# A change to a kernel

A Trainium2 kernel in raw Bass. Each change is traced through the code before it is run; then its result is given, and at the end why.

## The inputs

From the reference program:

~~~python
kernel_name = 'mk_adj_resnorm_d2_adj_r2_372e08'
_drawn_inputs = setup_inputs
def setup_inputs(seed: int=0):
    np.random.seed(seed)
    _w = jnp.asarray
    def _rec_inputs():
        import jax
        import jax.numpy as jnp
        _gk = jax.random.key(seed)
        x = -0.0004776 + 1.001 * jax.random.normal(jax.random.fold_in(_gk, 1), (1354, 512), jnp.float32)
        _a = jax.random.bernoulli(jax.random.fold_in(_gk, 2), 0.0118168, (1354, 1354))
        _a = jnp.logical_or(_a, jnp.eye(1354, dtype=bool))
        _af = _a.astype(jnp.float32)
        adj = _af
        return (x, adj)
    x, adj = _rec_inputs()
    def _L0_gnn_setup():
        import jax, jax.numpy as jnp
        import numpy as np
        N, H, E, HEADS = (1500, 512, 10000, 8)
        DK = H // HEADS
        key = jax.random.key(seed)
        k1, k2, k3, k4 = jax.random.split(key, 4)
        inst_feature = jax.random.normal(k1, (N, H), dtype=jnp.float32)
        rel_pair_index = jax.random.randint(k2, (E, 2), 0, N, dtype=jnp.int64)
        agg = jnp.zeros((N, N), dtype=jnp.float32)
        agg = agg.at[rel_pair_index[:, 0], rel_pair_index[:, 1]].set(1.0)
        agg = agg.at[jnp.arange(N), jnp.arange(N)].set(1.0)
        std = float(np.sqrt(2.0 / (H + DK)))
        Wq = jax.random.normal(k3, (H, H), dtype=jnp.float32) * std
        Wk = jax.random.normal(k4, (H, H), dtype=jnp.float32) * std
        bq = jnp.zeros((H,), dtype=jnp.float32)
        bk = jnp.zeros((H,), dtype=jnp.float32)
        return {'inst_feature': inst_feature, 'aggregator_matrix': agg, 'rel_pair_index': rel_pair_index, 'Wq': Wq, 'bq': bq, 'Wk': Wk, 'bk': bk}
    _L0_gnn_all = _L0_gnn_setup()
    _L0_gnn_in = {k: v for k, v in _L0_gnn_all.items() if k in ('rel_pair_index', 'Wq', 'bq', 'Wk', 'bk')}
    del _L0_gnn_all
    def _L1_gnn_setup():
        import jax, jax.numpy as jnp
        import numpy as np
        N = 4096
        D = 512
        def adjacent_mat(adj):
            adj = adj + jnp.eye(adj.shape[0], dtype=adj.dtype)
            deg = jnp.sum(adj, axis=1)
            dinv = jnp.where(deg > 0, deg ** (-0.5), 0.0).astype(adj.dtype)
            return dinv[:, None] * adj * dinv[None, :]
        key = jax.random.key(seed)
        k1, k2 = jax.random.split(key)
        x = jax.random.normal(k1, (N, D), dtype=jnp.float32)
        Coefficient2 = 1e-08 * jnp.ones((N, N), dtype=jnp.float32)
        A = jax.random.uniform(k2, (N, N), dtype=jnp.float32)
        return {'x': x, 'Coefficient2': Coefficient2, 'A': A}
    _L1_gnn_all = _L1_gnn_setup()
    _L1_gnn_in = {k: v for k, v in _L1_gnn_all.items() if k in ()}
    del _L1_gnn_all
    return {'x': x, 'adj': adj, 'L0_gnn_rel_pair_index': _L0_gnn_in['rel_pair_index'], 'L0_gnn_Wq': _L0_gnn_in['Wq'], 'L0_gnn_bq': _L0_gnn_in['bq'], 'L0_gnn_Wk': _L0_gnn_in['Wk'], 'L0_gnn_bk': _L0_gnn_in['bk']}
def setup_inputs(seed=0):
    import zlib
    import numpy as np
    out = dict(_drawn_inputs(seed))
    spreads = {'L0_gnn_bq': (0.0, 0.8), 'L0_gnn_bk': (0.0, 0.8)}
    factors = {'L0_gnn_Wq': 4.81, 'L0_gnn_Wk': 4.595}
    for name, (base, spread) in spreads.items():
        noise = np.random.default_rng([zlib.crc32(name.encode()), seed]).standard_normal(out[name].shape)
        drawn = base * np.exp(spread * noise) if base else spread * noise
        out[name] = jnp.asarray(drawn.astype(out[name].dtype))
    for name, factor in factors.items():
        out[name] = (out[name] * factor).astype(out[name].dtype)
    return out
~~~

## The kernel

This version passes the check below. Parts that the changes do not touch are left out, as marked.

~~~python
import concourse.bass as bass
from concourse import mybir
from concourse.alu_op_type import AluOpType as ALU
from contextlib import ExitStack
import numpy as np
ACT = mybir.ActivationFunctionType
AX = mybir.AxisListType
f32, bf16, f16, i32 = mybir.dt.float32, mybir.dt.bfloat16, mybir.dt.float16, mybir.dt.int32
P = 128
N, H = 1354, 512
HEADS = 8
DK = H // HEADS
E = 10000
C = -(-N // P)
NP = C * P
TAIL = N - (C - 1) * P
EC = -(-E // P)
EFULL = E // EC
EREST = E - EFULL * EC
HC = H // P
STAGES = 3
DIAG = 1e-7
EPS = 1e-5
E_ZERO = float(np.exp(-DIAG))
FAR = 1e30
XS, ZS = 2048.0, 64.0
EXPONENT = 0x7F800000
TOP = 127 + 14 + 127
GROUP_A = list(range(0, 6))
GROUP_B = list(range(6, C))
X_LOADS = [(0, 3), (3, 7), (7, C)]
BLOCK = 16
ECP = -(-EC // BLOCK) * BLOCK
HU = H + 3
PARTS = [(0, 6), (6, 9), (9, C)]
AHEAD = list(range(0, 5))
BESIDE = list(range(5, C))
BEFORE_LOOP1B, IN_LOOP2, IN_LOOP3, IN_LOOP4 = 1, 2, 1, 1
ROWS_V = (1, 3, 5)
ROWS_S = tuple(r for r in range(C) if r not in ROWS_V)
SUB, OBJ, USED, SUB1, KEY = range(5)
EX_S, EX_0, EX_D, EX_ONE, EX_FIRST, EX_N = 0, HEADS, 2 * HEADS, 3 * HEADS, 3 * HEADS + 1, 3 * HEADS + 2
class Steps:
    def __init__(self, eng, sem, base=0, by=1):
        self.eng, self.sem, self.base, self.by, self.n = eng, sem, base, by, 0
    def __call__(self, instruction):
        instruction.then_inc(self.sem, self.by)
        self.n += self.by
        self.eng.wait_ge(self.sem, self.base + self.n)
PACK_STEPS, SCORE_STEPS, LOOP2_STEPS, ROW_STEPS, LOOP3_STEPS, SUM_STEPS = 5, 3, 12, 12, 17, 3
LOOP4_STEPS, TOTAL_STEPS = 18, 2
def build(nc, x, adj, adj_t, pairs, wq_t, bq, wk_t, bk, out):
    ctx = ExitStack()
    with ctx:
        ctx.enter_context(nc.allow_non_contiguous_dma(reason="the adjacency's diagonal"))
        def sb(name, shape, dt):
            return ctx.enter_context(nc.sbuf_tensor(name, shape, dt))
        def sem(name):
            return ctx.enter_context(nc.semaphore(name))
        at = sb("at", [P, C, NP], f16)
        bm = sb("bm", [P, C, NP], f16)
        xs = sb("xs", [P, C, H], f32)
        u = sb("u", [P, C, HU], f32)
        terms = sb("terms", [P, 2, C, H], f16)
        work = sb("work", [P, ECP * P], f16)
        stage = sb("stage", [P, STAGES * NP], f32)
        gath = sb("gath", [P, 2, H], f32)
        gath_u = sb("gath_u", [P, HU], f32)
        gath_t = sb("gath_t", [P, 2, HC, P], f32)
        biases = sb("biases", [1, 2, H], f32)
# ... lines 71 to 80 left out
        row_x = words[:, 18 * P + 3 * H:18 * P + 4 * H]
        row_x0 = words[:, 18 * P + 4 * H:18 * P + 5 * H]
        stg = stage[:, :].rearrange("p (s n) -> p s n", s=STAGES)
        w_sb = stage[:, 0:2 * HC * H].rearrange("p (w c n) -> p w c n", w=2, c=HC)
        pair_rows = stage[:, 0:2 * N].rearrange("p (w n) -> p w n", w=2)
        bm_e = stage[:, 2 * N:2 * N + NP // 2].bitcast(f16)
        node_row = stage[:, 2 * N + NP // 2:2 * N + NP].bitcast(f16)
        ident = sb("ident", [P, P], f32)
        ident16 = sb("ident16", [P, P], f16)
        ones = sb("ones", [P, P], f32)
        ones16 = sb("ones16", [P, P], f16)
        above16 = sb("above16", [P, P], f16)
        slot_row = sb("slot_row", [P, P], f16)
        slot_id = sb("slot_id", [P, EC], f32)
        raw = sb("raw", [P, EC, 2], i32)
        pf = sb("pf", [P, EC, 2], f32)
        pg = sb("pg", [P, EC, 2], f32)
        ok = sb("ok", [P, EC], f32)
        ok2 = sb("ok2", [P, EC], f32)
        at_idx = sb("at_idx", [P, EC], i32)
        kept = sb("kept", [P, EC], f32)
        code = sb("code", [P, EC, 3], f16)
        rank = sb("rank", [P, EC], f32)
        onecol = sb("onecol", [P, EC], f32)
        total16 = sb("total16", [P, 1], f16)
        base = sb("base", [P, 2], f32)
        count_i = sb("count_i", [P, 2], i32)
        tiles_i = sb("tiles_i", [P, 1], i32)
        slots = sb("slots", [P, EC, 5], f32)
        scores = sb("scores", [P, EC, HEADS], f32)
        exps = sb("exps", [P, EC, EX_N], f32)
        so = sb("so", [P, 5], f32)
        so_i = sb("so_i", [P, 2], i32)
        other = sb("other", [P, 2], f32)
        ahead = sb("ahead", [P, 1], f32)
        earlier = sb("earlier", [P, 4], f32)
        slot_col = sb("slot_col", [P, P], f32)
        same = sb("same", [P, P], f32)
        same_row = sb("same_row", [P, P], f32)
        same_key = sb("same_key", [P, P], f32)
        s8 = sb("s8", [P, HEADS], f32)
        s_other = sb("s_other", [P, HEADS], f32)
        m8 = sb("m8", [P, HEADS], f32)
        m_new = sb("m_new", [P, HEADS], f32)
        ex = sb("ex", [P, EX_N], f32)
        ex_other = sb("ex_other", [P, EX_N], f32)
        z_sum = sb("z_sum", [P, EX_N], f32)
        zz = sb("zz", [P, HEADS], f32)
        shares = sb("shares", [P, 3, HEADS], f32)
        wcd = sb("wcd", [P, 3], f32)
        coef = sb("coef", [P, 5], f32)
        change = sb("change", [P, EC, 1], f32)
        spot = sb("spot", [P, 3], f32)
        spot_i = sb("spot_i", [P, 1], i32)
        one_z = sb("one_z", [P, C], f32)
        ratio = sb("ratio", [P, C], f32)
        a_ii = sb("a_ii", [P, C], f32)
        row_a = sb("row_a", [P, C], f32)
        col_a = sb("col_a", [P, C], f32)
        squares = sb("squares", [P, 2, C], f32)
        roots = sb("roots", [P, 2, C], f32)
        inverse = sb("inverse", [P, 2, C], f32)
        dinv_x = sb("dinv_x", [P, C], f32)
        dinv_z = sb("dinv_z", [P, C], f32)
        peak = sb("peak", [P, 5], f32)
        peak_i = sb("peak_i", [1, 4], i32)
        scale = sb("scale", [P, 2], f32)
        stats = sb("stats", [P, C, 6], f32)
# ... lines 149 to 154 left out
        ps = ctx.enter_context(nc.psum_tensor("ps", [P, 8, 512], f32))
        u_rows = nc.dram_tensor("u_rows", [N, HU], f32).ap()
        x1_rows = nc.dram_tensor("x1_rows", [N + P, H], f32).ap()
        v_rows = nc.dram_tensor("v_rows", [EC * P, H], f32).ap()
# ... lines 159 to 168 left out
        pool_step = sem("pool_step")
        pool_passed = sem("pool_passed")
        idx_ready = sem("idx_ready")
        kept_in = sem("kept_in")
# ... lines 173 to 192 left out
        u_stored = sem("u_stored")
        nodes_ready = sem("nodes_ready")
        x1_stored = sem("x1_stored")
        l1_step = sem("l1_step")
        score_step = sem("score_step")
        l1_onehot = sem("l1_onehot")
        l1_packed = sem("l1_packed")
        l1_slots = sem("l1_slots")
        idx_taken = sem("idx_taken")
        l1_sub = sem("l1_sub")
        l1_obj = sem("l1_obj")
# ... lines 204 to 238 left out
        l4_x1 = sem("l4_x1")
        l4_x0 = sem("l4_x0")
        l4_bm = sem("l4_bm")
        l4_dz = sem("l4_dz")
        l4_done = sem("l4_done")
# ... lines 244 to 268 left out
        x_rows = x[0:(C - 1) * P, :].rearrange("(c p) d -> p c d", p=P)
        adj_flat = adj_t.rearrange("a b -> (a b)").rearrange("(n o) -> n o", o=1)
        def ax_bank(i):
            return i if i < 8 else i - 3
        def rows_cast(eng, r):
            if r in ROWS_V:
                eng.wait_ge(rows_v, ROWS_V.index(r) + 1)
            else:
                eng.wait_ge(rows_s, ROWS_S.index(r) + 1)
        def loop_tiles(eng):
            eng.wait_ge(tiles_ready, 1)
            return eng.value_load(tiles_i[0:1, 0:1], min_val=1, max_val=EC)
        block = ctx.enter_context(nc.Block())
        @block.sync
        def _(sp):
# ... lines 284 to 292 left out
            for k in range(C):
# ... lines 294 to 296 left out
                rows = P if k < C - 1 else TAIL
                sp.dma_start(stg[0:rows, k % STAGES, 0:N], adj_t[k * P:k * P + rows, :]).then_inc(stage_in[k % STAGES], 16)
            sp.dma_start(a_ii[:, 0:C - 1].rearrange("p (c o) -> p c o", o=1), bass.AP(tensor=adj_t.tensor, offset=0, ap=[[N + 1, P], [P * (N + 1), C - 1], [1, 1]])).then_inc(aii_in, 16)
            sp.dma_start(a_ii[0:TAIL, C - 1:C],
                         bass.AP(tensor=adj_t.tensor, offset=(C - 1) * P * (N + 1), ap=[[N + 1, TAIL], [1, 1]])).then_inc(aii_in, 16)
            sp.dma_start(biases[0:1, 0, :], bq.rearrange("(o n) -> o n", o=1)).then_inc(bias_in, 16)
            sp.dma_start(biases[0:1, 1, :], bk.rearrange("(o n) -> o n", o=1)).then_inc(bias_in, 16)
            for r in range(C):
# ... lines 305 to 310 left out
                rows = P if r < C - 1 else TAIL
                sp.dma_start(stg[0:rows, n % STAGES, 0:N], adj[r * P:r * P + rows, :]).then_inc(stage_in[n % STAGES], 16)
            sp.wait_ge(rows_s, len(ROWS_S))
            sp.wait_ge(rows_v, len(ROWS_V))
            sp.dma_start(w_sb[:, 0, :, :], wq_t.rearrange("(c p) n -> p c n", p=P)).then_inc(w_in, 16)
            sp.dma_start(w_sb[:, 1, :, :], wk_t.rearrange("(c p) n -> p c n", p=P)).then_inc(w_in, 16)
            for m, (lo, hi) in enumerate(PARTS):
# ... lines 318 to 321 left out
                for i in range(lo, hi):
                    rows = P if i < C - 1 else TAIL
                    sp.wait_ge(x1_ready, i + 1)
                    sp.dma_start(x1_rows[i * P:i * P + rows, :], xs[0:rows, i, :]).then_inc(x1_stored, 16)
            tiles = loop_tiles(sp)
            sp.wait_ge(x1_fixed, tiles * 16)
            sp.sem_inc(s_passed, 1)
            sp.wait_ge(xt_lo, C)
            for i in range(C):
                rows = P if i < C - 1 else TAIL
                sp.dma_start(xs[0:rows, i, :], x1_rows[i * P:i * P + rows, :]).then_inc(x1_in, 16)
            for i in range(C):
                rows = P if i < C - 1 else TAIL
                sp.wait_ge(scaled, i + 1)
                sp.dma_start(out[i * P:i * P + rows, :], xs[0:rows, i, :]).then_inc(out_done, 16)
            sp.wait_ge(out_done, 16 * C)
        @block.gpsimd
        def _(pool):
            step = Steps(pool, pool_step)
            for t in (ident, ident16, above16):
                v = 1.0 if t is above16 else 0.0
                pool.memset(t[:, :], v).then_inc(pool_step, 1)
                step.n += 1
            pool.wait_ge(pool_step, step.n)
            for t in (ident, ident16):
                pool.affine_select(out=t[:, :], in_=t[:, :], compare_op=ALU.not_equal, fill=1.0, base=0,
                                   pattern=[[-1, P]], channel_multiplier=1).then_inc(consts, 1)
            pool.affine_select(out=above16[:, :], in_=above16[:, :], compare_op=ALU.is_gt, fill=0.0, base=0,
                               pattern=[[1, P]], channel_multiplier=-1).then_inc(consts, 1)
            imp = dict(allow_small_or_imprecise_dtypes=True)
            pool.iota(slot_row[:, :], pattern=[[1, P]], base=1, channel_multiplier=0, **imp).then_inc(consts, 1)
            pool.iota(slot_id[:, :], pattern=[[P, EC]], base=0, channel_multiplier=1, **imp).then_inc(consts, 1)
            pool.iota(slot_col[:, :], pattern=[[1, P]], base=0, channel_multiplier=0, **imp).then_inc(consts, 1)
            pool.wait_ge(idx_ready, 1)
            for c in range(EC):
                pool.indirect_dma_start(out=kept[:, c:c + 1], out_offset=None, in_=adj_flat,
                                        in_offset=bass.IndirectOffsetOnAxis(ap=at_idx[:, c:c + 1], axis=0)).then_inc(kept_in, 16)
            def pool_wait(signal, value):
                pool.wait_ge(signal, value)
                pool.sem_inc(pool_passed, 1)
            tiles = loop_tiles(pool)
            def take_indices(t, n):
                pool.tensor_copy(so_i[:, :], slots[:, bass.ds(t, 1), 0:2].rearrange("p o f -> p (o f)")).then_inc(idx_taken, 1)
                pool_wait(idx_taken, n)
            def gather_x(w, done):
                pool.indirect_dma_start(out=gath[:, w, :], out_offset=None, in_=x,
                                        in_offset=bass.IndirectOffsetOnAxis(ap=so_i[:, w:w + 1], axis=0)).then_inc(done, 16)
            with pool.Fori(0, tiles) as t:
                pool_wait(l1_slots, t + 1)
                take_indices(t, t + 1)
                gather_x(1, l1_obj)
                gather_x(0, l1_sub)
                pool_wait(l1_tile, t + 2)
            pool.wait_ge(u_stored, 16 * C)
            pool.sem_inc(pool_passed, 1)
            with pool.Fori(0, tiles) as t:
                take_indices(t, tiles + t + 1)
                pool.indirect_dma_start(out=gath_u[:, :], out_offset=None, in_=u_rows,
                                        in_offset=bass.IndirectOffsetOnAxis(ap=so_i[:, 0:1], axis=0)).then_inc(l3_u, 16)
                gather_x(1, l3_obj)
                gather_x(0, l3_sub)
                pool_wait(l3_tile, t + 1)
                pool.dma_start(v_rows[bass.ts(t, P), :], prod).then_inc(v_stored, 16)
                pool_wait(v_stored, t * 16 + 16)
                pool.sem_inc(prod_free, 1)
            pool.iota(node_row, pattern=[[1, NP]], base=0, channel_multiplier=0, **imp).then_inc(nodes_ready, 1)
            pool.wait_ge(x1_stored, 16 * C)
            pool.sem_inc(pool_passed, 1)
            with pool.Fori(0, tiles) as t:
                pool_wait(l4_tile, t + 1)
                take_indices(t, tiles * 2 + t + 1)
                pool.indirect_dma_start(out=row_x0, out_offset=None, in_=x1_rows[0:N, :],
                                        in_offset=bass.IndirectOffsetOnAxis(ap=so_i[:, 0:1], axis=0)).then_inc(l4_x0, 16)
                for w, matrix in ((0, adj), (1, adj_t)):
                    pool.indirect_dma_start(out=pair_rows[:, w, :], out_offset=None, in_=matrix,
                                            in_offset=bass.IndirectOffsetOnAxis(ap=so_i[:, 0:1], axis=0)).then_inc(l4_bm, 16)
                with pool.Fori(0, tiles) as o:
                    pool.dma_start(v_other, v_rows[bass.ts(o, P), :]).then_inc(l4_v, 16)
                    pool_wait(l4_sum, t * tiles + o + 1)
                pool_wait(l4_x0, t * 16 + 16)
                pool_wait(l4_x1, t + 1)
                pool.indirect_dma_start(out=x1_rows, out_offset=bass.IndirectOffsetOnAxis(ap=spot_i[:, 0:1], axis=0),
                                        in_=row_x, in_offset=None).then_inc(x1_fixed, 16)
                pool_wait(x1_fixed, t * 16 + 16)
                pool.sem_inc(row_free, 1)
        @block.scalar
        def _(act):
            act.wait_ge(scale_ready, 1)
            for k in range(C):
                act.activation(terms[:, 0, k, :], xs[:, k, :], ACT.Copy, scale=scale[:, 0:1]).then_inc(x_hi, 1)
                if k % 2 == 0:
                    act.wait_ge(stage_in[k % STAGES], 16 * (k // STAGES + 1))
                    rows = P if k < C - 1 else TAIL
                    if k == C - 1:
                        act.wait_ge(pads, 11)
                    act.activation(at[0:rows, k, 0:N], stg[0:rows, k % STAGES, 0:N], ACT.Copy,
                                   accum_out=col_a[0:rows, k:k + 1]).then_inc(at_even, 1)
            def ax_evacuate(i, bank):
                act.wait_ge(ax_done, i + 1)
                act.activation(u[:, i, 0:H], ps[:, bank, :], ACT.Copy, scale=scale[:, 1:2]).then_inc(ax_out, 1)
            def adj_rows(r):
                n = C + r
                rows = P if r < C - 1 else TAIL
                act.wait_ge(stage_in[n % STAGES], 16 * (n // STAGES + 1))
                act.activation(bm[0:rows, r, 0:N], stg[0:rows, n % STAGES, 0:N], ACT.Copy,
                               accum_out=row_a[0:rows, r:r + 1]).then_inc(rows_s, 1)
            for r in (0, 2, 4):
                adj_rows(r)
            for i in GROUP_A:
                ax_evacuate(i, i)
            def roots_of(m):
                lo, hi = PARTS[m]
                act.wait_ge(var0, m + 1)
                act.activation(roots[:, :, lo:hi], squares[:, :, lo:hi], ACT.Sqrt).then_inc(std0, 1)
            def dense_norm(m):
                act.wait_ge(nmr_ready, m + 1)
                for i in range(*PARTS[m]):
                    act.activation(xs[:, i, :], xs[:, i, :], ACT.Identity, scale=inverse[:, 0, i:i + 1],
                                   bias=nmr[:, i:i + 1]).then_inc(x1_ready, 1)
            def high_terms(m):
                act.wait_ge(x1_ready, PARTS[m][1])
                for i in range(*PARTS[m]):
                    act.activation(terms[:, 0, i, :], xs[:, i, :], ACT.Copy, scale=dinv_x[:, i:i + 1]).then_inc(xt_hi, 1)
# ... lines 445 to 463 left out
            def bx_evacuate(i):
                act.wait_ge(bx_done, i + 1)
                act.activation(u[:, i, 0:H], ps[:, i % 5, :], ACT.Copy).then_inc(bx_out, 1)
# ... lines 467 to 482 left out
            act.activation(warm[:, :], warm[:, :], ACT.Sqrt).then_inc(warmed, 1)
            for i in BESIDE[:-IN_LOOP4]:
                bx_evacuate(i)
            with act.Fori(0, tiles) as t:
                act.wait_ge(l4_var, t + 1)
                act.activation(coef[:, 4:5], coef[:, 3:4], ACT.Sqrt, bias=eps_c[:, 0:1]).then_inc(l4_root, 1)
                with act.If(t < 1):
                    for i in BESIDE[-IN_LOOP4:]:
                        bx_evacuate(i)
            for i in range(C):
# ... lines 493 to 498 left out
        def _(pe):
            def together_step(k, first, last, bank_free, ready, matrix, done, chunks=GROUP_A):
                ready(k)
                for i in chunks:
                    if first:
                        bank_free(i)
                    for s in range(2):
                        m = pe.matmul(ps[:, i, :], matrix[:, k, i * P:(i + 1) * P], terms[:, s, k, :],
                                      start=first and s == 0, stop=last and s == 1)
                    if last:
                        m.then_inc(done, 1)
            def in_turn(first, last, bank_free, bank_of, matrix, done):
                def one_chunk(i):
                    bank_free(i)
                    for k in range(C):
                        for s in range(2):
                            m = pe.matmul(ps[:, bass.ds(bank_of(i), 1), :].rearrange("p o d -> p (o d)"),
                                          matrix[:, k, bass.ts(i, P)], terms[:, s, k, :],
                                          start=(k == 0 and s == 0), stop=(k == C - 1 and s == 1))
                    m.then_inc(done, 1)
                if last - first == 1:
                    one_chunk(first)
                else:
                    with pe.Fori(first, last) as i:
                        one_chunk(i)
            pe.wait_ge(consts, 6)
            pe.wait_ge(peak_found, 1)
            pe.transpose(ps[0:1, 7, 0:P], peak[:, 0:1], ident[:, :]).then_inc(peak_row, 1)
            pe.wait_ge(pads, 11)
            pe.wait_ge(scale_found, 1)
            pe.matmul(ps[:, 7, P:P + 2], ones[0:1, :], peak_i[0:1, 2:4].bitcast(f32), start=True, stop=True).then_inc(scale_row, 1)
            for k in range(C):
                pe.wait_ge(at_odd if k % 2 else at_even, k // 2 + 1)
                together_step(k, k == 0, k == C - 1, lambda i: None, lambda k: pe.wait_ge(x_lo, k + 1), at, ax_done)
            in_turn(6, 8, lambda i: None, lambda i: i, at, ax_done)
            in_turn(8, C, lambda i: pe.wait_ge(ax_out, i - 2), lambda i: i - 3, at, ax_done)
            pe.wait_ge(ax_out, 5)
            def bx_step(k):
                together_step(k, k == 0, k == C - 1, lambda i: None, lambda k: pe.wait_ge(xt_lo, k + 1), bm, bx_done, AHEAD)
            def bx_chunks(first, n):
                for i in BESIDE[first:first + n]:
                    in_turn(i, i + 1, lambda i: pe.wait_ge(bx_out, i - 4), lambda i: i % 5, bm, bx_done)
            for k in range(0, 7):
                pe.wait_ge(bm_ready, k + 1)
                bx_step(k)
            pe.wait_ge(base_in, 1)
            pe.wait_ge(ax_out, C)
            pe.matmul(ps[:, 5, 0:1], above16[:, :], total16[:, :], start=True, stop=True)
            pe.matmul(ps[:, 5, 1:2], ones16[:, :], total16[:, :], start=True, stop=True).then_inc(base_done, 1)
            pe.wait_ge(bm_ready, C)
            for k in range(7, C):
                bx_step(k)
            tiles = loop_tiles(pe)
            with pe.Fori(0, tiles) as t:
                for c in range(EC):
                    if c % BLOCK == 0:
                        pe.wait_ge(l1_onehot, t * (ECP // BLOCK) + c // BLOCK + 1)
                    m = pe.matmul(ps[:, 7, 0:3], onehot[:, c // BLOCK, :, c % BLOCK], code[:, c, :], start=(c == 0), stop=(c == EC - 1))
                m.then_inc(l1_packed, 1)
            pe.wait_ge(w_in, 32)
            pe.wait_ge(bias_in, 32)
            bx_chunks(0, BEFORE_LOOP1B)
            with pe.Fori(0, tiles) as t:
                pe.wait_ge(l1_tile, t + 1)
                for w, got in ((1, l1_obj), (0, l1_sub)):
                    pe.wait_ge(got, 16 * t + 16)
                    for c in range(HC):
                        m = pe.transpose(ps[:, 5 if w else 7, c * P:(c + 1) * P], gath[:, w, c * P:(c + 1) * P], ident[:, :])
                    m.then_inc(l1_turned, 1)
                for n, (w, done) in enumerate(((1, l1_k), (0, l1_q))):
                    pe.matmul(ps[:, 5 + w, :], ones[0:1, :], biases[0:1, w, :], start=True, stop=False)
                    pe.wait_ge(l1_turned_sb, 2 * t + 1 + n)
                    for c in range(HC):
                        m = pe.matmul(ps[:, 5 + w, :], gath_t[:, w, c, :], w_sb[:, w, c, :], start=False, stop=(c == HC - 1))
                    m.then_inc(done, 1)
            with pe.Fori(0, tiles) as t:
                with pe.Fori(0, tiles) as o:
                    pe.wait_ge(id_diag, t * tiles + o + 1)
                    pe.matmul(ps[:, 7, 0:2 * P], ones[:, :], words[:, 8 * P:10 * P], start=True, stop=True).then_inc(id_row, 1)
                    pe.wait_ge(s_diag, t * tiles + o + 1)
                    for g in range(2):
                        m = pe.matmul(ps[:, 5 + g, :], ones[:, :], words[:, g * 512:(g + 1) * 512], start=True, stop=True)
                    m.then_inc(s_row, 1)
                with pe.If(t < 1):
                    bx_chunks(BEFORE_LOOP1B, IN_LOOP2)
            with pe.Fori(0, tiles) as t:
                pe.wait_ge(l3_diag, t + 1)
                pe.matmul(ps[:, 7, 0:P], ones[:, :], diag[:, 8, :], start=True, stop=True).then_inc(l3_row, 1)
                with pe.Fori(0, tiles) as o:
                    pe.wait_ge(l3_same, t * tiles + o + 1)
                    pe.matmul(ps[:, 6, 0:EX_N], same[:, :], ex_other[:, :], start=True, stop=True).then_inc(l3_sum, 1)
                with pe.If(t < 1):
                    bx_chunks(BEFORE_LOOP1B + IN_LOOP2, IN_LOOP3)
            placed = BEFORE_LOOP1B + IN_LOOP2 + IN_LOOP3
            bx_chunks(placed, len(BESIDE) - placed - IN_LOOP4)
            def change_product(c, done, added, before):
                if c >= 2:
                    pe.wait_ge(added, before + c - 1)
                for s in range(2):
                    m = pe.matmul(ps[:, 6 + c % 2, :], bm_e[:, c * P:(c + 1) * P], dz[:, s, :], start=(s == 0), stop=(s == 1))
                m.then_inc(done, 1)
            with pe.Fori(0, tiles) as t:
                with pe.If(t > 0):
                    pe.wait_ge(l4_dz, t + 1)
                    for c in range(C):
                        change_product(c, l4_done, l4_added, t * C)
                pe.wait_ge(l4_diag, t + 1)
                pe.matmul(ps[:, 7, 0:P], ones[:, :], diag[:, 8, :], start=True, stop=True).then_inc(l4_row, 1)
                with pe.Fori(0, tiles) as o:
                    pe.wait_ge(l4_v, (t * tiles + o) * 16 + 16)
                    pe.wait_ge(l4_same, t * tiles + o + 1)
                    pe.matmul(ps[:, 6, :], same[:, :], v_other, start=True, stop=True).then_inc(l4_sum, 1)
                with pe.If(t < 1):
                    bx_chunks(len(BESIDE) - IN_LOOP4, IN_LOOP4)
            pe.wait_ge(l4_dz, tiles + 1)
            change_product(0, last_done, last_added, 0)
            change_product(1, last_done, last_added, 0)
            pe.wait_ge(bx_out, C)
            for k in range(C):
                if k + 2 < C:
                    change_product(k + 2, last_done, last_added, 0)
                together_step(k, k == 0, k == C - 1, lambda i: None, lambda k: pe.wait_ge(zt_lo, k + 1), at, y_done)
            pe.wait_ge(last_added, C)
            in_turn(6, 8, lambda i: None, lambda i: i, at, y_done)
            in_turn(8, C, lambda i: pe.wait_ge(y_added, i - 7), lambda i: i - 8, at, y_done)
        @block.vector
        def _(dve):
# ... lines 626 to 632 left out
            dve.memset(at[:, C - 1, :], 0.0).then_inc(pads, 1)
            dve.memset(at[:, 0:C - 1, N:NP], 0.0).then_inc(pads, 1)
            dve.memset(bm[:, C - 1, :], 0.0).then_inc(pads, 1)
            dve.memset(bm[:, 0:C - 1, N:NP], 0.0).then_inc(pads, 1)
            dve.memset(ones[:, :], 1.0).then_inc(pads, 1)
            dve.sem_inc(prod_free, 1)
            dve.sem_inc(row_free, 1)
            dve.sem_inc(l1_tile, 1)
            dve.sem_inc(l4_dz, 1)
            dve.sem_inc(l4_done, C)
            dve.sem_inc(l4_added, C)
            main(dve.memset(ones16[:, :], 1.0))
            main(dve.memset(onecol[:, :], 1.0))
# ... lines 646 to 668 left out
            main(dve.tensor_reduce(peak[0:1, 4:5], ps[0:1, 7, 0:P], AX.X, ALU.max))
            main(dve.tensor_scalar(peak_i[:, 0:1], peak[0:1, 4:5].bitcast(i32), EXPONENT, None, ALU.bitwise_and))
            main(dve.tensor_scalar(peak_i[:, 1:2], peak_i[:, 0:1], float(32 << 23), None, ALU.max))
            main(dve.tensor_scalar(peak_i[:, 2:3], peak_i[:, 1:2], -1.0, float(TOP << 23), ALU.mult, ALU.add))
# ... lines 673 to 687 left out
            def dense_finish(m):
                lo, hi = PARTS[m]
                dve.wait_ge(std0, m + 1)
                main(dve.reciprocal(inverse[:, :, lo:hi], roots[:, :, lo:hi]))
                dve.tensor_scalar(dinv_x[:, lo:hi], inverse[:, 1, lo:hi], XS, None, ALU.mult).then_inc(v_step, 1)
                dve.tensor_scalar(dinv_z[:, lo:hi], inverse[:, 1, lo:hi], 0.5 * ZS / XS, None, ALU.mult).then_inc(v_step, 1)
                dve.scalar_tensor_tensor(nmr[:, lo:hi], mv[:, lo:hi, 0], -1.0, inverse[:, 0, lo:hi], ALU.mult, ALU.mult).then_inc(v_step, 1)
                dve.tensor_scalar(u[:, lo:hi, H + 2], inverse[:, 1, lo:hi], XS, None, ALU.mult).then_inc(v_step, 1)
                main.n += 4
                dve.wait_ge(v_step, main.n)
                dve.sem_inc(nmr_ready, 1)
                dve.sem_inc(counts_ready, 1)
            def low_term(i):
                dve.wait_ge(xt_hi, i + 1)
                dve.scalar_tensor_tensor(terms[:, 1, i, :], xs[:, i, :], dinv_x[:, i:i + 1], terms[:, 0, i, :],
                                         ALU.mult, ALU.subtract).then_inc(xt_lo, 1)
            def two_way(first, last):
                for r in range(first, last):
                    if r in ROWS_V:
                        n = C + r
                        dve.wait_ge(stage_in[n % STAGES], 16 * (n // STAGES + 1))
                        dve.tensor_scalar(bm[:, r, 0:N], stg[:, n % STAGES, 0:N], 1.0, 0.0, ALU.mult, ALU.add,
                                          accum_out=row_a[:, r:r + 1]).then_inc(rows_v, 1)
                    rows_cast(dve, r)
                    main(dve.tensor_tensor(bm[:, r, :], bm[:, r, :], at[:, r, :], ALU.add))
                    dve.scalar_tensor_tensor(bm[:, r, r * P:(r + 1) * P], ident16[:, :], 2.0, bm[:, r, r * P:(r + 1) * P],
                                             ALU.mult, ALU.add).then_inc(bm_ready, 1)
# ... lines 715 to 742 left out
            def low_terms(first, last):
                for i in range(first, last):
                    low_term(i)
# ... lines 746 to 761 left out
            dve.wait_ge(base_done, 1)
            main(dve.tensor_copy(base[:, :], ps[:, 5, 0:2]))
            main(dve.scalar_tensor_tensor(rank[:, :], rank[:, :], base[:, 0:1], ok[:, :], ALU.add, ALU.mult))
            main(dve.tensor_scalar(count_i[:, 0:1], base[:, 1:2], 1.0, float(P - 1), ALU.max, ALU.add))
            dve.tensor_scalar(tiles_i[:, :], count_i[:, 0:1], 7, None, ALU.logical_shift_right).then_inc(tiles_ready, 1)
            tiles = loop_tiles(dve)
            def held(t, table):
                return table[:, bass.ds(t, 1), :].rearrange("p o f -> p (o f)")
            def spread(columns, n):
                return columns.rearrange("p (h o) -> p h o", o=1).to_broadcast([P, n, P])
            def eyes(n):
                return ident[:, :].rearrange("p (o s) -> p o s", o=1).to_broadcast([P, n, P])
            with dve.Fori(0, tiles) as t:
# ... lines 775 to 785 left out
                step(dve.tensor_scalar(so[:, SUB1:SUB1 + 1], so[:, SUB:SUB + 1], so[:, USED:USED + 1], -1.0, ALU.add, ALU.add))
                dve.tensor_copy(held(t, slots), so[:, :]).then_inc(l1_slots, 1)
                step(dve.tensor_scalar(rank[:, :], rank[:, :], -float(P), None, ALU.add))
                assert step.n == PACK_STEPS, step.n
                dve.wait_ge(l1_slots, t + 1)
            with dve.Fori(0, tiles) as t:
                step = Steps(dve, score_step, t * SCORE_STEPS)
                step(dve.tensor_copy(so[:, :], held(t, slots)))
                dve.wait_ge(l1_q, t + 1)
                dve.wait_ge(l1_k_sb, t + 1)
# ... lines 796 to 801 left out
            with dve.Fori(0, tiles) as t:
                step = Steps(dve, l2_step, t * LOOP2_STEPS)
                dve.tensor_copy(so[:, :], held(t, slots)).then_inc(l2_step, 1)
                dve.tensor_copy(s8[:, :], held(t, scores)).then_inc(l2_step, 1)
                dve.memset(m8[:, :], DIAG).then_inc(l2_step, 1)
                dve.memset(earlier[:, :], 0.0).then_inc(l2_step, 1)
                step.n = 4
                step(dve.tensor_copy(ahead[:, :], slot_id[:, bass.ds(t, 1)]))
                dve.sem_inc(v_passed, 1)
                with dve.Fori(0, tiles) as o:
                    turn = t * tiles + o
                    one = Steps(dve, row_step, turn * ROW_STEPS)
                    dve.tensor_copy(s_other[:, :], held(o, scores)).then_inc(row_step, 1)
                    one.n += 1
                    one(dve.tensor_copy(other[:, :], held(o, slots)[:, SUB1:KEY + 1]))
                    dve.tensor_tensor(diag[:, 8:10, :], eyes(2), spread(other[:, :], 2), ALU.mult).then_inc(id_diag, 1)
                    dve.tensor_tensor(diag[:, 0:HEADS, :], eyes(HEADS), spread(s_other[:, :], HEADS), ALU.mult).then_inc(s_diag, 1)
# ... lines 819 to 822 left out
                    dve.tensor_scalar(same[:, :], same_row[:, :], -1.0, FAR, ALU.add, ALU.mult).then_inc(row_step, 1)
                    dve.wait_ge(row_step, one.base + one.n)
                    one.n += 1
                    dve.scalar_tensor_tensor(same_row[:, :], slot_col[:, :], ahead[:, :], same_row[:, :], ALU.is_lt, ALU.mult,
# ... lines 827 to 842 left out
                step(dve.tensor_scalar(ex[:, EX_D:EX_D + HEADS], m8[:, :], -1.0, DIAG, ALU.mult, ALU.add))
                dve.sem_inc(l2_arg, 1)
                step(dve.tensor_scalar(ex[:, EX_ONE:EX_ONE + 1], earlier[:, 1:2], 0.0, so[:, USED:USED + 1], ALU.is_equal, ALU.mult))
                step(dve.tensor_scalar(ex[:, EX_FIRST:EX_FIRST + 1], earlier[:, 0:1], 0.0, so[:, USED:USED + 1], ALU.is_equal, ALU.mult))
# ... lines 847 to 850 left out
            with dve.Fori(0, tiles) as t:
                step = Steps(dve, l3_step, t * LOOP3_STEPS)
                step(dve.tensor_copy(so[:, :], held(t, slots)))
                dve.tensor_scalar(diag[:, 8, :], ident[:, :], so[:, SUB1:SUB1 + 1], None, ALU.mult).then_inc(l3_diag, 1)
                dve.memset(z_sum[:, :], 0.0).then_inc(l3_step, 1)
                step.n += 1
                step(dve.tensor_copy(ex[:, :], held(t, exps)))
                dve.wait_ge(l3_row, t + 1)
                dve.sem_inc(v_passed, 1)
                with dve.Fori(0, tiles) as o:
                    turn = t * tiles + o
                    one = Steps(dve, sum_step, turn * SUM_STEPS)
                    dve.tensor_copy(ex_other[:, :], held(o, exps)).then_inc(sum_step, 1)
                    one.n += 1
                    one(dve.tensor_copy(other[:, 0:1], held(o, slots)[:, SUB1:SUB1 + 1]))
                    dve.tensor_scalar(same[:, :], ps[:, 7, 0:P], other[:, 0:1], None, ALU.is_equal).then_inc(l3_same, 1)
                    dve.wait_ge(l3_sum, turn + 1)
# ... lines 868 to 891 left out
            with dve.Fori(0, tiles) as t:
                with dve.If(t > 0):
                    dve.wait_ge(bx_out, C)
                    for c in range(C):
                        dve.wait_ge(l4_done, C * t + c + 1)
                        dve.tensor_tensor(u[:, c, 0:H], u[:, c, 0:H], ps[:, 6 + c % 2, :], ALU.add).then_inc(l4_added, 1)
                    dve.wait_ge(l4_added, C * t + C)
                    dve.sem_inc(v_passed, 1)
                dve.sem_inc(l4_tile, 1)
                step = Steps(dve, l4_step, t * LOOP4_STEPS)
                step(dve.tensor_copy(so[:, :], held(t, slots)))
                dve.tensor_scalar(diag[:, 8, :], ident[:, :], so[:, SUB1:SUB1 + 1], None, ALU.mult).then_inc(l4_diag, 1)
                dve.wait_ge(row_free, t + 1)
# ... lines 905 to 911 left out
                step(dve.tensor_copy(spot_i[:, :], spot[:, 2:3]))
                dve.wait_ge(nodes_ready, 1)
                step(dve.tensor_scalar(bm_e[:, :], node_row, so[:, SUB:SUB + 1], 2.0, ALU.is_equal, ALU.mult))
                dve.wait_ge(l4_bm, t * 32 + 32)
                step(dve.tensor_tensor(pair_rows[:, 0, :], pair_rows[:, 0, :], pair_rows[:, 1, :], ALU.add))
                step(dve.tensor_tensor(bm_e[:, 0:N], bm_e[:, 0:N], pair_rows[:, 0, :], ALU.add))
                dve.wait_ge(l4_row, t + 1)
                dve.sem_inc(v_passed, 1)
                with dve.Fori(0, tiles) as o:
                    turn = t * tiles + o
                    one = Steps(dve, total_step, turn * TOTAL_STEPS)
                    one(dve.tensor_copy(other[:, 0:1], held(o, slots)[:, SUB1:SUB1 + 1]))
                    dve.tensor_scalar(same[:, :], ps[:, 7, 0:P], other[:, 0:1], None, ALU.is_equal).then_inc(l4_same, 1)
                    dve.wait_ge(l4_sum, turn + 1)
                    one(dve.tensor_tensor(row_x, row_x, ps[:, 6, :], ALU.subtract))
                    assert one.n == TOTAL_STEPS, one.n
                dve.sem_inc(v_passed, 1)
                step(dve.bn_stats(stats[:, 0, :], row_x))
                dve.sem_inc(v_passed, 1)
                step(dve.bn_aggr(coef[:, 2:4], stats[:, 0, :]))
                dve.sem_inc(l4_var, 1)
                dve.wait_ge(l4_root, t + 1)
                step(dve.reciprocal(coef[:, 1:2], coef[:, 4:5]))
                step(dve.tensor_scalar(row_x, row_x, coef[:, 2:3], coef[:, 1:2], ALU.subtract, ALU.mult))
                dve.sem_inc(l4_x1, 1)
                dve.wait_ge(l4_x0, t * 16 + 16)
                step(dve.tensor_tensor(row_x0, row_x, row_x0, ALU.subtract))
                step(dve.tensor_scalar(dz[:, 0, :], row_x0, coef[:, 0:1], None, ALU.mult))
                step(dve.scalar_tensor_tensor(dz[:, 1, :], row_x0, coef[:, 0:1], dz[:, 0, :], ALU.mult, ALU.subtract))
                dve.sem_inc(l4_dz, 1)
                assert step.n == LOOP4_STEPS, step.n
            for i in range(C + 1):
# ... lines 944 to 964 left out
def kernel(x, adj, L0_gnn_rel_pair_index, L0_gnn_Wq, L0_gnn_bq, L0_gnn_Wk, L0_gnn_bk):
# ... lines 966 to 968 left out
    laid_out = {
        "x": np.ascontiguousarray(x),
        "adj": np.ascontiguousarray(adj),
        "adj_t": np.ascontiguousarray(np.asarray(adj).T),
        "pairs": np.ascontiguousarray(L0_gnn_rel_pair_index),
        "wq_t": np.ascontiguousarray(np.asarray(L0_gnn_Wq).T),
# ... lines 975 to 979 left out
    args = [nc.dram_tensor(f"in_{k}", a.shape, mybir.dt.from_np(a.dtype), kind="ExternalInput").ap() for k, a in laid_out.items()]
    out = nc.dram_tensor("out", (N, H), f32, kind="ExternalOutput").ap()
# ... lines 982 to 985 left out
~~~

## The check

Each version is built for the chip and then run in the instruction-level simulator with its race detector on. The run must end, and the outputs must be finite and agree with the reference within bounds. A version can fail by a data race, a semaphore race, a deadlock, NaN or inf, wrong values, a read of memory that it has not written, or a refusal by the build. The simulator fills memory that was never written with NaN and refuses most reads of bytes that still belong to an earlier tile.

## Change 1, to the kernel above

~~~diff
--- before.py
+++ after.py
@@ -35,7 +35,8 @@
 PARTS = [(0, 6), (6, 9), (9, C)]
 AHEAD = list(range(0, 5))
 BESIDE = list(range(5, C))
-BEFORE_LOOP1B, IN_LOOP2, IN_LOOP3, IN_LOOP4 = 1, 2, 1, 1
+STEPS_TO_RANKS, STEPS_TO_PACK = 7, 11
+BEFORE_QK, AFTER_QK, IN_LOOP2, IN_LOOP3, IN_LOOP4 = 1, 1, 1, 1, 1
 ROWS_V = (1, 3, 5)
 ROWS_S = tuple(r for r in range(C) if r not in ROWS_V)
 SUB, OBJ, USED, SUB1, KEY = range(5)
@@ -111,6 +112,7 @@
         exps = sb("exps", [P, EC, EX_N], f32)
         so = sb("so", [P, 5], f32)
         so_i = sb("so_i", [P, 2], i32)
+        row_i = sb("row_i", [P, 2], i32)
         other = sb("other", [P, 2], f32)
         ahead = sb("ahead", [P, 1], f32)
         earlier = sb("earlier", [P, 4], f32)
@@ -360,8 +362,8 @@
                 pool.wait_ge(signal, value)
                 pool.sem_inc(pool_passed, 1)
             tiles = loop_tiles(pool)
-            def take_indices(t, n):
-                pool.tensor_copy(so_i[:, :], slots[:, bass.ds(t, 1), 0:2].rearrange("p o f -> p (o f)")).then_inc(idx_taken, 1)
+            def take_indices(t, n, into=so_i):
+                pool.tensor_copy(into[:, :], slots[:, bass.ds(t, 1), 0:2].rearrange("p o f -> p (o f)")).then_inc(idx_taken, 1)
                 pool_wait(idx_taken, n)
             def gather_x(w, done):
                 pool.indirect_dma_start(out=gath[:, w, :], out_offset=None, in_=x,
@@ -372,10 +374,17 @@
                 gather_x(1, l1_obj)
                 gather_x(0, l1_sub)
                 pool_wait(l1_tile, t + 2)
+            def gather_rows():
+                for dst, matrix, done in ((row_x0, x1_rows[0:N, :], l4_x0), (pair_rows[:, 0, :], adj, l4_bm), (pair_rows[:, 1, :], adj_t, l4_bm)):
+                    pool.indirect_dma_start(out=dst, out_offset=None, in_=matrix,
+                                            in_offset=bass.IndirectOffsetOnAxis(ap=row_i[:, 0:1], axis=0)).then_inc(done, 16)
+            pool.iota(node_row, pattern=[[1, NP]], base=0, channel_multiplier=0, **imp).then_inc(nodes_ready, 1)
+            pool.wait_ge(x1_stored, 16 * C)
             pool.wait_ge(u_stored, 16 * C)
-            pool.sem_inc(pool_passed, 1)
+            take_indices(0, tiles + 1, row_i)
+            gather_rows()
             with pool.Fori(0, tiles) as t:
-                take_indices(t, tiles + t + 1)
+                take_indices(t, tiles + t + 2)
                 pool.indirect_dma_start(out=gath_u[:, :], out_offset=None, in_=u_rows,
                                         in_offset=bass.IndirectOffsetOnAxis(ap=so_i[:, 0:1], axis=0)).then_inc(l3_u, 16)
                 gather_x(1, l3_obj)
@@ -384,17 +393,11 @@
                 pool.dma_start(v_rows[bass.ts(t, P), :], prod).then_inc(v_stored, 16)
                 pool_wait(v_stored, t * 16 + 16)
                 pool.sem_inc(prod_free, 1)
-            pool.iota(node_row, pattern=[[1, NP]], base=0, channel_multiplier=0, **imp).then_inc(nodes_ready, 1)
-            pool.wait_ge(x1_stored, 16 * C)
-            pool.sem_inc(pool_passed, 1)
             with pool.Fori(0, tiles) as t:
                 pool_wait(l4_tile, t + 1)
-                take_indices(t, tiles * 2 + t + 1)
-                pool.indirect_dma_start(out=row_x0, out_offset=None, in_=x1_rows[0:N, :],
-                                        in_offset=bass.IndirectOffsetOnAxis(ap=so_i[:, 0:1], axis=0)).then_inc(l4_x0, 16)
-                for w, matrix in ((0, adj), (1, adj_t)):
-                    pool.indirect_dma_start(out=pair_rows[:, w, :], out_offset=None, in_=matrix,
-                                            in_offset=bass.IndirectOffsetOnAxis(ap=so_i[:, 0:1], axis=0)).then_inc(l4_bm, 16)
+                with pool.If(t > 0):
+                    take_indices(t, tiles * 2 + t + 1, row_i)
+                    gather_rows()
                 with pool.Fori(0, tiles) as o:
                     pool.dma_start(v_other, v_rows[bass.ts(o, P), :]).then_inc(l4_v, 16)
                     pool_wait(l4_sum, t * tiles + o + 1)
@@ -538,7 +541,7 @@
             def bx_chunks(first, n):
                 for i in BESIDE[first:first + n]:
                     in_turn(i, i + 1, lambda i: pe.wait_ge(bx_out, i - 4), lambda i: i % 5, bm, bx_done)
-            for k in range(0, 7):
+            for k in range(0, STEPS_TO_RANKS):
                 pe.wait_ge(bm_ready, k + 1)
                 bx_step(k)
             pe.wait_ge(base_in, 1)
@@ -546,7 +549,7 @@
             pe.matmul(ps[:, 5, 0:1], above16[:, :], total16[:, :], start=True, stop=True)
             pe.matmul(ps[:, 5, 1:2], ones16[:, :], total16[:, :], start=True, stop=True).then_inc(base_done, 1)
             pe.wait_ge(bm_ready, C)
-            for k in range(7, C):
+            for k in range(STEPS_TO_RANKS, STEPS_TO_PACK):
                 bx_step(k)
             tiles = loop_tiles(pe)
             with pe.Fori(0, tiles) as t:
@@ -557,7 +560,9 @@
                 m.then_inc(l1_packed, 1)
             pe.wait_ge(w_in, 32)
             pe.wait_ge(bias_in, 32)
-            bx_chunks(0, BEFORE_LOOP1B)
+            for k in range(STEPS_TO_PACK, C):
+                bx_step(k)
+            bx_chunks(0, BEFORE_QK)
             with pe.Fori(0, tiles) as t:
                 pe.wait_ge(l1_tile, t + 1)
                 for w, got in ((1, l1_obj), (0, l1_sub)):
@@ -571,6 +576,7 @@
                     for c in range(HC):
                         m = pe.matmul(ps[:, 5 + w, :], gath_t[:, w, c, :], w_sb[:, w, c, :], start=False, stop=(c == HC - 1))
                     m.then_inc(done, 1)
+            bx_chunks(BEFORE_QK, AFTER_QK)
             with pe.Fori(0, tiles) as t:
                 with pe.Fori(0, tiles) as o:
                     pe.wait_ge(id_diag, t * tiles + o + 1)
@@ -580,7 +586,7 @@
                         m = pe.matmul(ps[:, 5 + g, :], ones[:, :], words[:, g * 512:(g + 1) * 512], start=True, stop=True)
                     m.then_inc(s_row, 1)
                 with pe.If(t < 1):
-                    bx_chunks(BEFORE_LOOP1B, IN_LOOP2)
+                    bx_chunks(BEFORE_QK + AFTER_QK, IN_LOOP2)
             with pe.Fori(0, tiles) as t:
                 pe.wait_ge(l3_diag, t + 1)
                 pe.matmul(ps[:, 7, 0:P], ones[:, :], diag[:, 8, :], start=True, stop=True).then_inc(l3_row, 1)
@@ -588,8 +594,8 @@
                     pe.wait_ge(l3_same, t * tiles + o + 1)
                     pe.matmul(ps[:, 6, 0:EX_N], same[:, :], ex_other[:, :], start=True, stop=True).then_inc(l3_sum, 1)
                 with pe.If(t < 1):
-                    bx_chunks(BEFORE_LOOP1B + IN_LOOP2, IN_LOOP3)
-            placed = BEFORE_LOOP1B + IN_LOOP2 + IN_LOOP3
+                    bx_chunks(BEFORE_QK + AFTER_QK + IN_LOOP2, IN_LOOP3)
+            placed = BEFORE_QK + AFTER_QK + IN_LOOP2 + IN_LOOP3
             bx_chunks(placed, len(BESIDE) - placed - IN_LOOP4)
             def change_product(c, done, added, before):
                 if c >= 2:
~~~

### Trace

1. The diff in order.
 - Constants: `STEPS_TO_RANKS, STEPS_TO_PACK = 7, 11`. The chunk counts become `BEFORE_QK, AFTER_QK, IN_LOOP2, IN_LOOP3, IN_LOOP4 = 1, 1, 1, 1, 1`.
 - SBUF: new `row_i`, [P, 2] i32.
 - Pool: `take_indices` gains `into`. New `gather_rows` fills `row_x0` and both halves of `pair_rows` through `row_i`, signalling `l4_x0` and `l4_bm`.
 - Pool: the `node_row` iota, the `x1_stored` wait and the gathers for tile 0 move ahead of loop 3. Two bare `pool_passed` increments go. The `idx_taken` targets shift.
 - Pool, loop 4: index copy and gathers run only under `pool.If(t > 0)`.
 - PE: `bx_step` is split at 7 and 11. One B-product chunk moves from loop 2 to just before it.

2. PE step split. N = 1354, so C = 11. The loops are `range(0, 7)`, `range(7, 11)` and `range(11, 11)`. The third is empty, so steps 0 to 10 still run before the pack loop. The last one, k = 10, carries `stop` and `bx_done`. This is the old order exactly.

3. PE chunks. `BESIDE` is 5..10. Before: 5 | 6, 7 in loop 2 | 8 in loop 3 | 9 after | 10 in loop 4. Now: 5 before QK, 6 after QK, 7 in loop 2, 8 in loop 3. Then `placed` = 4 and 6 - 4 - 1 = 1 gives chunk 9, and chunk 10 stays in loop 4. Each chunk is issued once and in order, so `bx_done` still counts to 11 for `bx_evacuate(i)`.

4. Can chunk 6 stall PE for ever in its new place? It waits for `bx_out` >= 2 and writes bank 6 % 5 = 1. Chunk 5 already needs `bx_out` >= 1 before the QK loop, so the scalar queue evacuates at least chunk 0 before it depends on QK work. The placement of evacuations 1 to 4 is in lines 467 to 482, left out. Evacuation 1 itself needs only `bx_done` >= 2, met by step k = 10. A stall would need the scalar queue to put evacuation 1 behind loop 2 work that PE has not started. No printed line does so. A small doubt stays.

5. Bank conflicts around chunk 6. QK uses banks 5, 6, 7, and loop 2 uses 5, 6, 7. Chunk 6 touches only bank 1, whose earlier content is released by `bx_out` >= 2. It starts its group with `start=(k == 0 and s == 0)`, and the Trainium skill's PSUM page limits that clear to the bank and quadrants written. No other group is open in bank 1.

6. `idx_taken` values, for tiles = 3. Loop 1b takes 1, 2, 3. The early copy waits for `tiles + 1` = 4. Loop 3 uses `tiles + t + 2`: 5, 6, 7. Loop 4 skips t = 0, then `tiles * 2 + t + 1` gives 8 at t = 1 and 9 at t = 2. For tiles = 1: 1, 2, 3, and nothing in loop 4. Every target is one above the preceding count.

7. `l4_x0` and `l4_bm`. The early call gives 16 and 32, matching `t * 16 + 16` and `t * 32 + 32` at t = 0. At t = 1 they reach 32 and 64. Could tile 1's DMAs add to an incomplete tile 0 count? Pool executes `pool_wait(l4_x0, t * 16 + 16)` in each trip. DVE passes `l4_bm` before producing `l4_x1`, which pool awaits. Both transfers have landed before the next trip.

8. Lifetime of the index tiles. Loop 3 rewrites `so_i`, while the early DMAs may still read their indices; those are in `row_i`, a separate tile, so they are untouched. `row_i` is next written at t = 1 of loop 4, after the completions of step 7. Its first read is behind `pool_wait(idx_taken, n)`, which also closes the Pool-to-Pool hazard in the skill's GPSIMD page. Loop 3's first `so_i` write follows the loop 1b wait `l1_tile` >= tiles + 1, after the last gathers were consumed. The content is `slots[:, 0, 0:2]`, written by the pack loop and observed through `l1_slots`.

9. Does moving `x1_stored` early create a cycle? It needs all 11 stores on SP, each behind `x1_ready`. PE's `bx_step(10)` waits `xt_lo` >= 11, `low_term` waits `xt_hi`, and `high_terms` waits `x1_ready`. PE runs that step before even the pack loop. So all eleven `x1_ready` increments are due without loop 3. SP's store loop also precedes its `x1_fixed` wait. The wait is satisfiable. `u_stored` was already awaited here.

10. Do the early gathers read settled `x1_rows`? The stores are covered by 16 * 11. The other writer is the scatter in loop 4, which begins after these gathers are awaited by `l4_x0`. For t >= 1 the gather still follows the `x1_fixed` wait of t - 1. Values match the former version.

11. `pair_rows` is `stage` columns 0:2708, and `w_sb` is columns 0:4096. `node_row` is 3412:4116, also overlapping `w_sb`. So both new writes would be fatal beside QK matmuls. Pool's loop 1b ends on `l1_tile` >= tiles + 1, the seed plus one per tile. DVE waits `l1_q` >= t + 1 near the head of its own tile, and `l1_q` rides on the last matmul that reads `w_sb`. The increment of `l1_tile` is in the unprinted 796 to 801, following that wait, as no printed DVE line of the QK loop above it increments it. With that, the weights are dead. The `stg` users finished before `w_sb` was loaded. Printed loops 2 and 3 use no `stage` view.

12. `row_x0` is `words` 4352:4864. Loop 2's printed uses are `words` 0:1280 for the diagonals. Loop 3 uses `diag` and `prod`, whose range is in lines 71 to 80, left out. `prod` and `v_other` would have places within the three H-wide ones, 18P to 18P + 3H, below `row_x`. No printed access meets 4352:4864 in loops 2 and 3. `onehot` covers `work`, but the pack loop ended before pool's `l1_slots` and `l1_tile` waits could all pass. First DVE write to `row_x0` follows the `l4_x0` wait.

13. The lost `pool_passed` increments. No printed wait reads that semaphore. The `x1_stored` and `u_stored` waits are now followed by the `idx_taken` copy and its wait, so the DMAs stay behind both.

14. Legality and space. `row_i` is i32 in SBUF, as `so_i` was, and the f32-to-i32 copy is the same operation. `row_i` itself holds 8 bytes per partition. `pool.If` has the form used on other engines. `v_other` loads still follow `l4_tile`, and `nodes_ready` is still incremented once.

15. Weighing. The riskiest new access is the early write into `stage` over `w_sb`, closed by `pool_wait(l1_tile, t + 2)` behind DVE's `l1_q` wait. Residual doubts are the unprinted `words` layout and the evacuation order on the scalar queue. The counters and lifetimes all agree, so a pass is expected.

Verdict before the run: it passes the check (chance of passing: 83 in 100).

### Result

The version passed the check.

## Why change 1 passed

A near version failed with a data race:

~~~text
RaceCondition: Single-core race (core 0)
WRITE(so_i) without proper synchronization with prior op READ(so_i) that updates l4_bm to 32, but this WRITE only waited on l4_bm >= 0.
Prior Instruction I-504 :  PL DMACopy out=[dt.float32@stage_set+1354:[[4224, 128], [1, 1354]]] in=[dt.float32@in_adj_t_set:[[1354, 1354], [1, 1354]], dt.int32@so_i_set:[[2, 128], [1, 1]], R[Pool_last_index_502]] queue=qPoolDynamic mode=Copy oob_is_err=True cce_op=AluOpType.bypass single_packet=False ant_dge_precooked=False  update:S[l4_bm]+=16
Current Instruction I-510 :  PL TensorCopy out=[dt.int32@so_i_set:[[2, 128], [1, 2]]] in=[dt.float32@slots_set:R[Pool_tmp_515][[395, 128], [1, 2]]]  update:S[idx_taken]++1
~~~

From that version to this one:

~~~diff
--- before.py
+++ after.py
@@ -113,4 +113,5 @@
         so = sb("so", [P, 5], f32)
         so_i = sb("so_i", [P, 2], i32)
+        row_i = sb("row_i", [P, 2], i32)
         other = sb("other", [P, 2], f32)
         ahead = sb("ahead", [P, 1], f32)
@@ -362,6 +363,6 @@
                 pool.sem_inc(pool_passed, 1)
             tiles = loop_tiles(pool)
-            def take_indices(t, n):
-                pool.tensor_copy(so_i[:, :], slots[:, bass.ds(t, 1), 0:2].rearrange("p o f -> p (o f)")).then_inc(idx_taken, 1)
+            def take_indices(t, n, into=so_i):
+                pool.tensor_copy(into[:, :], slots[:, bass.ds(t, 1), 0:2].rearrange("p o f -> p (o f)")).then_inc(idx_taken, 1)
                 pool_wait(idx_taken, n)
             def gather_x(w, done):
@@ -377,9 +378,9 @@
                 for dst, matrix, done in ((row_x0, x1_rows[0:N, :], l4_x0), (pair_rows[:, 0, :], adj, l4_bm), (pair_rows[:, 1, :], adj_t, l4_bm)):
                     pool.indirect_dma_start(out=dst, out_offset=None, in_=matrix,
-                                            in_offset=bass.IndirectOffsetOnAxis(ap=so_i[:, 0:1], axis=0)).then_inc(done, 16)
+                                            in_offset=bass.IndirectOffsetOnAxis(ap=row_i[:, 0:1], axis=0)).then_inc(done, 16)
             pool.iota(node_row, pattern=[[1, NP]], base=0, channel_multiplier=0, **imp).then_inc(nodes_ready, 1)
             pool.wait_ge(x1_stored, 16 * C)
             pool.wait_ge(u_stored, 16 * C)
-            take_indices(0, tiles + 1)
+            take_indices(0, tiles + 1, row_i)
             gather_rows()
             with pool.Fori(0, tiles) as t:
@@ -395,6 +396,6 @@
             with pool.Fori(0, tiles) as t:
                 pool_wait(l4_tile, t + 1)
-                take_indices(t, tiles * 2 + t + 2)
                 with pool.If(t > 0):
+                    take_indices(t, tiles * 2 + t + 1, row_i)
                     gather_rows()
                 with pool.Fori(0, tiles) as o:
~~~

The easiest place to break is the index list of the early gathers. `gather_rows()` is issued before loop 3 and nothing waits for `l4_x0` or `l4_bm` until loop 4, while loop 3's first `take_indices(t, tiles + t + 2)` rewrites `so_i` at once. The passing version keeps the early indices apart: `take_indices(0, tiles + 1, row_i)` fills `row_i`, and the gathers use `ap=row_i[:, 0:1]`.

The near version used `so_i` for both. Its message names the pair: I-504, the gather from `in_adj_t` that reads `so_i` and takes `l4_bm` to 32, and I-510, a Pool copy into `so_i` that waited only on `l4_bm >= 0`. I-510 reads `slots` at a register offset, so it is likely loop 3's copy. The rule, from the message, is that overwriting a DMA's index operand must be ordered after that DMA's completion; the wait on `idx_taken` orders only the copies.

`row_i` is next written under `pool.If(t > 0)`. By then `pool_wait(l4_x0, t * 16 + 16)` and `pool_wait(l4_x1, t + 1)` of the trip before have passed, and DVE raises `l4_x1` only after `dve.wait_ge(l4_bm, t * 32 + 32)`. In the kernel before the change these same waits protected `so_i`, since its row gathers were issued only inside loop 4.

The trace in hindsight. The forecast was right. Step 8 decided it: it separates `row_i` from loop 3's writes of `so_i`, the pair in the near version's message, and step 7 supplies the completions that free `row_i` at t = 1. Recounting gives the same figures: `idx_taken` 4, then 5 to 7, then 8 and 9 for three tiles; `node_row` at 3412:4116; `row_x0` at 4352:4864.

Steps 4, 11 and 12 rested partly on left-out lines: evacuations 1 to 4, the increment of `l1_tile`, and the places of `prod`, `v_other` and `onehot`. The pass settles those doubts for the simulated run: no stall, and no reported overlap of the early writes with `w_sb` or `words`. It settles nothing about the chip.

To carry over. When an indirect DMA is issued earlier than its completion is awaited, check every later write of its index tile as well as its destination, up to the first wait that covers that DMA. A wait on the copy that filled the indices does not cover the DMA's read.
